# A change to a kernel

A Trainium2 kernel in raw Bass. Each change is traced through the code before it is run; then its result is given, and at the end why.

## The inputs

From the reference program:

~~~python
kernel_name = 'mk_audio_tower_d1_tok_audfeat512_r4_6cce78'
~~~

The reference program's inputs, by name, type and shape:

~~~text
x: float32 [64, 750, 128]
L0_tok_W: float32 [128, 2048]
L0_tok_b: float32 [128]
L0_attn_gamma: float32 [128]
L0_attn_beta: float32 [128]
L0_attn_wq1: float32 [512, 128]
L0_attn_wqd: float32 [512, 3]
L0_attn_wk1: float32 [512, 128]
L0_attn_wkd: float32 [512, 3]
L0_attn_wv1: float32 [512, 128]
L0_attn_wvd: float32 [512, 3]
L0_attn_wout: float32 [128, 512]
L0_ffn_gate_weight: float32 [16, 128]
L0_ffn_w1: float32 [16, 512, 128]
L0_ffn_w2: float32 [16, 128, 512]
~~~

## The kernel

This version passes the check below. Parts that the changes do not touch are left out, as marked.

~~~python
from contextlib import ExitStack
import concourse.bass as bass
from concourse import mybir
F32 = mybir.dt.float32
BF16 = mybir.dt.bfloat16
I32 = mybir.dt.int32
U32 = mybir.dt.uint32
ALU = mybir.AluOpType
ACT = mybir.ActivationFunctionType
AXX = mybir.AxisListType.X
B, T, D = 64, 750, 128
P, S = 16, 8
NT = 93
MR = NT + 1
H, DH = 8, 64
E, F = 16, 512
EPS = 1e-5
GB = 4
NG = B // GB
GT = GB * NT
QB = H * DH // 128
NBLK = 3 * QB
CAP = B * NT + 128
ROWS = E * CAP + 128
NTILE = (2 * B * NT + E * 127) // 128
FB = F // 128
ESTRIDE = 32
C_IOTA, C_BASE, C_TILE, C_BLK, C_REP, C_END = 0, E, 2 * E, 2 * E + 1, 2 * E + 1 + GB, 2 * E + 1 + GB + 128
def build(nc, x, w_tok, b_tok, gamma, beta, wq, wk, wv, cq, ck, cv, w_out, w_gate, w1, w2,
          c_ident, c_bias, c_tri, c_misc, out):
    rows = nc.dram_tensor("expert_rows", [ROWS, D], F32, kind="Internal").ap()
    ctx = ExitStack()
    with ctx:
        def sb(name, shape, dt=F32):
            return ctx.enter_context(nc.sbuf_tensor(name, shape, dt))
        def sem(name):
            return ctx.enter_context(nc.semaphore(name))
# ... lines 38 to 47 left out
        ident = sb("ident", [128, 128])
# ... lines 49 to 56 left out
        tokT = sb("tokT", [D, GT])
        resid = sb("resid", [NT, B * D])
        stat = sb("stat", [NT, GB, 6])
        mv = sb("mv", [NT, GB, 2])
        veps = sb("veps", [NT, GB])
        rstd = sb("rstd", [NT, GB])
        xn = sb("xn", [NT, GB, D])
# ... lines 64 to 69 left out
        prob = sb("prob", [NT, 2, 4, NT])
        probT = sb("probT", [NT, 2, 4, NT])
        rden = sb("rden", [NT, 2, 4])
        attn = sb("attn", [NT, H * DH])
        attnT = sb("attnT", [128, QB, NT])
        stat2 = sb("stat2", [NT, GB, 6])
        mv2 = sb("mv2", [NT, GB, 2])
        veps2 = sb("veps2", [NT, GB])
        rstd2 = sb("rstd2", [NT, GB])
        hn = [sb(f"hn{u}", [NT, GB, D]) for u in range(2)]
        hnT = sb("hnT", [D, GT])
# ... lines 81 to 87 left out
        egap = sb("egap", [NT, GB])
        wts = sb("wts", [NT, 2, GB])
        wden = sb("wden", [NT, GB])
# ... lines 91 to 103 left out
        NX, NO = 4, 4
# ... lines 105 to 122 left out
        ps = [ctx.enter_context(nc.psum_tensor(f"ps{i}", [128, 512], F32)) for i in range(3)]
        psTok, psP = ps[0], ps[1:3]
        psS = ctx.enter_context(nc.psum_tensor("psS", [128, 2, 512], F32))
        psO = ctx.enter_context(nc.psum_tensor("psO", [128, 2, 512], F32))
        psV = ctx.enter_context(nc.psum_tensor("psV", [128, 512], F32))
# ... lines 128 to 130 left out
        psHn = psO[:, 1, 0:GT]
# ... lines 132 to 141 left out
        tok_mm, tok_evac, tok_tr, res_evac = sem("tok_mm"), sem("tok_evac"), sem("tok_tr"), sem("res_evac")
        ln_stat, ln_mv, ln_veps, ln_rstd, xn_ready = (
            sem("ln_stat"), sem("ln_mv"), sem("ln_veps"), sem("ln_rstd"), sem("xn_ready"))
        xnT_tr, xnT_evac = sem("xnT_tr"), sem("xnT_evac")
        proj_mm, tap2_done, tap1_done, conv_done = (
            sem("proj_mm"), sem("tap2_done"), sem("tap1_done"), sem("conv_done"))
        v_tr, v_evac, s_mm, max_done, shift_done, exp_done = (
            sem("v_tr"), sem("v_evac"), sem("s_mm"), sem("max_done"), sem("shift_done"), sem("exp_done"))
        p_tr, p_evac, pv_mm, den_done, norm_done = (
            sem("p_tr"), sem("p_evac"), sem("pv_mm"), sem("den_done"), sem("norm_done"))
        a_tr, a_evac, out_mm, res_add = sem("a_tr"), sem("a_evac"), sem("out_mm"), sem("res_add")
        ln2_stat, ln2_mv, ln2_veps, ln2_rstd, hn_ready = (
            sem("ln2_stat"), sem("ln2_mv"), sem("ln2_veps"), sem("ln2_rstd"), sem("hn_ready"))
        hnT_tr, hnT_evac, gate_mm, logit_copy, top_done, topi_done, idxf_done = (
            sem("hnT_tr"), sem("hnT_evac"), sem("gate_mm"), sem("logit_copy"), sem("top_done"),
            sem("topi_done"), sem("idxf_done"))
        hot_done, mask_done, gap_done, egap_done, wden_done, w0_done, w1_done = (
            sem("hot_done"), sem("mask_done"), sem("gap_done"), sem("egap_done"), sem("wden_done"),
            sem("w0_done"), sem("w1_done"))
        rank_mm, pos_done, base_done, sel_done, slotf_done, slot_done, wsel_done, rw_done = (
            sem("rank_mm"), sem("pos_done"), sem("base_done"), sem("sel_done"), sem("slotf_done"), sem("slot_done"),
            sem("wsel_done"), sem("rw_done"))
        rwT_tr, rwT_evac = sem("rwT_tr"), sem("rwT_evac")
        scattered = sem("scattered")
        dve_step, tcol_ready, table_mm, table_ready, tail_ready, tails_out = (
            sem("dve_step"), sem("tcol_ready"), sem("table_mm"), sem("table_ready"), sem("tail_ready"), sem("tails_out"))
        xs_in = [sem(f"xs_in{k}") for k in range(NX)]
        xs_tr, xs_evac, up_mm, silu_done, sum_mm = (
            sem("xs_tr"), sem("xs_evac"), sem("up_mm"), sem("silu_done"), sem("sum_mm"))
        w_ready, tile_sum, part_tr, part_evac, mean_ready, down_mm, y_evac, y_rep, ymix_ready = (
# ... lines 172 to 176 left out
        def heads(psum, width):
            return psum[:NT, :, 0:4 * width].rearrange("p a (h c) -> p a h c", c=width)
        def wait(eng, s, value):
            if isinstance(value, int) and value <= 0:
                return
            eng.wait_ge(s, value)
        passed = sem("passed")
        def wait_apart(eng, s, value):
            wait(eng, s, value)
            if not isinstance(value, int):
                eng.sem_inc(passed, 1)
        class Stage:
            def __init__(self, on):
                self.tok, self.norm, self.proj, self.attn, self.gate, self.scat = on
                self.last = self.gate
        def stages(t):
            return Stage([0 <= t - k < NG for k in range(6)])
        FULL = Stage([True] * 6)
        LOOP_FROM, LOOP_PAIRS = 6, (NG - 6) // 2
        LAST_T = NG + 4
        def run(eng, step):
            for t in range(LOOP_FROM):
                step(t, t % 2, stages(t))
            with eng.Fori(0, LOOP_PAIRS) as r:
                for t in range(LOOP_FROM, LOOP_FROM + 2):
                    step(r * 2 + t, t % 2, FULL)
            for t in range(LOOP_FROM + 2 * LOOP_PAIRS, LAST_T + 1):
                step(t, t % 2, stages(t))
        PROJ = {(s, half_): (3 * s,) if half_ == 0 else (3 * s + 1, 3 * s + 2) for s in range(GB) for half_ in range(2)}
        def tails(eng, first):
            for e in range(first, E, 2):
                start = eng.value_load(taili[0:1, e:e + 1], min_val=0, max_val=E * CAP)
                eng.dma_start(rows[bass.ds(start, 128), :], zeros[:, :]).then_inc(tails_out, 16)
        block = ctx.enter_context(nc.Block())
        @block.sync
        def _(sp):
            sp.dma_start(xbuf[0][:].rearrange("p b r m -> p (b r m)"), x[:, bass.ds(0, GB * S * MR)]).then_inc(x_in[0], 16)
            sp.dma_start(xbuf[1][:].rearrange("p b r m -> p (b r m)"), x[:, bass.ds(GB * S * MR, GB * S * MR)]).then_inc(x_in[1], 16)
            for dst, src in ((wqkv[:, 0:QB, :], wq), (wqkv[:, QB:2 * QB, :], wk), (wqkv[:, 2 * QB:, :], wv),
                             (taps[:, 0:QB, :], cq), (taps[:, QB:2 * QB, :], ck), (taps[:, 2 * QB:, :], cv),
                             (wout[:, :, :], w_out), (wgate[:, :], w_gate)):
                sp.dma_start(dst, src).then_inc(proj_w_in, 16)
            with sp.Fori(0, (NG - 2) // 2) as r:
                for u in range(2):
                    sp.wait_ge(tok_mm, r * 2 + (u + 1))
                    sp.dma_start(xbuf[u][:].rearrange("p b r m -> p (b r m)"),
                                 x[:, bass.ds((r * 2 + (u + 2)) * (GB * S * MR), GB * S * MR)]).then_inc(x_in[u], 16)
            sp.wait_ge(tok_mm, NG)
            for u in range(2):
                sp.dma_start(w2s[2 + u], w2[:, 2 + u, :, :]).then_inc(late_w_in, 16)
            sp.wait_ge(zeros_ready, 1)
            sp.dma_start(rows[E * CAP:ROWS, :], zeros[:, :]).then_inc(zero_tile_out, 16)
            sp.wait_ge(tail_ready, 1)
            tails(sp, 0)
            sp.wait_ge(table_ready, 1)
            sp.wait_ge(scattered, 16 * 2 * B)
            sp.wait_ge(zero_tile_out, 16)
            sp.wait_ge(tails_out, 16 * E)
            def fetch(i, k):
                start = sp.value_load(tab[0:1, bass.ds(i, 1)], min_val=0, max_val=E * CAP)
                wait(sp, xs_tr, i - (NX - 1))
                sp.dma_start(xs[k][:, :], rows[bass.ds(start, 128), :]).then_inc(xs_in[k], 16)
            for k in range(NX):
                fetch(k, k)
# ... lines 241 to 243 left out
            with sp.Fori(0, NG // NO) as r:
                for u in range(NO):
                    sp.wait_ge(out_add, r * NO + (u + 1))
                    sp.dma_start(out[bass.ds((r * NO + u) * GB, GB), :, :].rearrange("b t d -> t b d"),
                                 osb[u][:, :].rearrange("t (b d) -> t b d", d=D)).then_inc(out_done[u], 16)
            for u in range(NO):
                sp.wait_ge(out_done[u], 16 * (NG // NO))
        @block.tensor
        def _(pe):
            pe.wait_ge(tok_w_in, 16)
            pe.wait_ge(small_in, 16 * 7)
            def tok_taps(t, u, first, count):
                if first == 0:
                    wait(pe, x_in[u], (t - u) * 8 + 16)
                    wait(pe, tok_evac, t)
                for p in range(first, first + count):
                    r, m = p % S, p // S
                    mm = nc.tensor.matmul(psTok[:, 0:GT], wtok[:, p, :], xbuf[u][:, :, r, m:m + NT],
                                          start=(p == 0), stop=(p == P - 1))
                if first + count == P:
                    mm.then_inc(tok_mm, 1)
            def proj(t, u, f, k):
                if k == 0:
                    wait(pe, xnT_evac, t - 1)
                    if isinstance(t, int) and t == 2:
                        pe.wait_ge(proj_w_in, 16 * 8)
                if k == 1 and f.norm:
                    wait(pe, res_evac, t)
                if k == 4 and f.norm:
                    wait(pe, xnT_evac, t)
                wait(pe, conv_done, (t - 2) * NBLK + (k - 1))
                nc.tensor.matmul(psP[(k + 1) % 2][:, 0:GT], wqkv[:, k, :], xnT[u][:, :], start=True,
                                 stop=True).then_inc(proj_mm, 1)
            def step(t, u, f):
                for s in range(GB):
                    n = (t - 3) * GB + s
                    prev = f.attn and s > 0 or f.last and s == 0
                    if prev:
                        pe.wait_ge(exp_done, n)
                        for a in range(2):
                            for hh in range(4):
# ... lines 285 to 287 left out
                    if f.attn:
                        if s == 0:
                            pe.wait_ge(conv_done, (t - 2) * NBLK)
                        wait(pe, a_evac, n - 1)
                        for j in range(QB):
                            mm = nc.tensor.transpose(psV[:NT, j * 128:(j + 1) * 128],
                                                     qkv[1 - u][:, 2 * QB + j, s, :], ident[:, :])
                        mm.then_inc(v_tr, 1)
                    if f.tok:
                        tok_taps(t, u, 4 * s, 2)
                    if f.attn:
                        if s == 0 and isinstance(t, int) and t == 3:
                            pe.wait_ge(bias_cast, 3)
                        wait(pe, p_evac, n * 2)
                        for a in range(2):
                            nc.tensor.matmul(psS[:NT, a, 0:4 * NT], ident16[:NT, :NT], bias[:, a, :],
# ... lines 304 to 311 left out
                    if prev:
                        pe.wait_ge(p_evac, n * 2)
                        pe.wait_ge(v_evac, n)
                        wait(pe, norm_done, n - 1)
                        wait(pe, res_add, n - 1)
                        if f.gate and s == 2:
                            wait(pe, hnT_evac, t - 3)
                        if f.gate and s == 3:
                            wait(pe, logit_copy, t - 3)
                        if f.scat and s == 0:
                            wait(pe, pos_done, t - 4)
                        for h in range(H):
                            mm = nc.tensor.matmul(psO[:NT, h // 4, (h % 4) * (DH + 1):(h % 4 + 1) * (DH + 1)],
                                                  probT[:, h % 2, h // 2, :], vrow[(s + 1) % 2][:, h, :],
                                                  start=True, stop=True)
                        mm.then_inc(pv_mm, 1)
                    if f.tok:
                        tok_taps(t, u, 4 * s + 2, 1)
                    if f.norm and s == 0:
                        wait(pe, tok_evac, t)
                        wait(pe, conv_done, (t - 2) * NBLK)
                        for b in range(GB):
                            mm = nc.tensor.transpose(psP[0][:NT, b * D:(b + 1) * D], tokT[:, b * NT:(b + 1) * NT],
                                                     ident[:, :])
                        mm.then_inc(tok_tr, 1)
                    if f.norm and s == 1:
                        wait(pe, xn_ready, t)
                        wait(pe, conv_done, (t - 2) * NBLK + 3)
                        for b in range(GB):
                            mm = nc.tensor.transpose(psP[1][:, b * NT:(b + 1) * NT], xn[:, b, :], ident[:NT, :NT])
                        mm.then_inc(xnT_tr, 1)
                    if f.proj:
                        for k in PROJ.get((s, 0), ()):
                            proj(t, u, f, k)
                    if f.attn and prev:
                        pe.wait_ge(v_evac, n + 1)
                    if f.scat and s == 0:
                        wait(pe, rw_done, t - 4)
                        wait(pe, a_evac, n - 1 if prev else B)
                        mm = nc.tensor.transpose(psRT, rw[:, :, :].rearrange("p b e -> p (b e)"),
                                                 ident[:NT, :NT])
                        if not prev:
                            mm.then_inc(rwT_tr, 1)
                    if prev:
                        pe.wait_ge(norm_done, n)
                        for j in range(QB):
                            mm = nc.tensor.transpose(psV[:, j * NT:(j + 1) * NT], attn[:, j * 128:(j + 1) * 128],
                                                     ident[:NT, :NT])
                        mm.then_inc(a_tr, 1)
                    if f.tok:
                        tok_taps(t, u, 4 * s + 3, 1)
                    if f.gate and s == 1:
                        wait(pe, hn_ready, t - 3)
                        for b in range(GB):
                            mm = nc.tensor.transpose(psHn[:, b * NT:(b + 1) * NT], hn[u][:, b, :],
                                                     ident[:NT, :NT])
                        mm.then_inc(hnT_tr, 1)
                    if f.gate and s == 2:
                        wait(pe, hnT_evac, t - 3)
                        for b in range(GB):
                            mm = nc.tensor.matmul(psGate[:, b * E:(b + 1) * E], hnT[:, b * NT:(b + 1) * NT],
                                                  wgate[:, :], start=True, stop=True)
                        mm.then_inc(gate_mm, 1)
# ... lines 375 to 379 left out
                            nc.tensor.matmul(psRank[:, (b + 1) * E:].rearrange("p (b e) -> p b e", e=E), ones16[:, :NT], later,
                                             start=False, stop=(b == GB - 2))
                        for b in range(GB):
                            mm = nc.tensor.matmul(psTot, ones16[:, :], mask[:, b * E:(b + 1) * E],
                                                  start=(b == 0), stop=(b == GB - 1))
                        mm.then_inc(rank_mm, 1)
                    if f.proj:
                        for k in PROJ.get((s, 1), ()):
                            proj(t, u, f, k)
                    if prev:
                        pe.wait_ge(a_evac, n)
                        if f.gate and s == 3:
                            wait(pe, base_done, t - 3)
                        for j in range(QB):
                            mm = nc.tensor.matmul(psWout, attnT[:, j, :], wout[:, j, :],
# ... lines 395 to 403 left out
            def turn(i, k, first=False):
                pe.wait_ge(xs_in[k], (i - k) * (16 // NX) + 16)
                if not first:
                    pe.wait_ge(xs_evac, i - 1)
                nc.tensor.transpose(psS[:, k % 2, 0:128], xs[k][:, :], ident[:, :]).then_inc(xs_tr, 1)
            def up(i, k, first=False):
                pe.wait_ge(w_ready, i + 1)
                pe.wait_ge(xs_evac, i + 1)
                if not first:
                    pe.wait_ge(silu_done, i - 1)
                for j in range(FB):
                    mm = nc.tensor.matmul(psO[:, k % 2, j * 128:(j + 1) * 128], wtile[k % 2][:, j * 128:(j + 1) * 128],
                                          xsT[k % 2][:, :], start=True, stop=True)
                mm.then_inc(up_mm, 1)
# ... lines 418 to 453 left out
            def mix(g, u):
                pe.wait_ge(rstage_done, g + 1)
                wait(pe, out_add, g - (NO - 1))
                nc.tensor.matmul(psOut[u], rstage[u][:, :], ymix[:, :, :].rearrange("p b d -> p (b d)"),
                                 start=True, stop=True).then_inc(mix_mm, 1)
# ... lines 459 to 464 left out
        def _(ac):
            ac.dma_start(wtok[:, :, :], w_tok).then_inc(tok_w_in, 16)
            for dst, src in ((btok[:, :], b_tok), (ident[:, :], c_ident), (gam[:, :], gamma), (bet[:, :], beta),
                             (bias32[:, :], c_bias), (tri32[:, :], c_tri), (misc[:, :], c_misc)):
                ac.dma_start(dst, src).then_inc(small_in, 16)
            ac.wait_ge(small_in, 16 * 7)
            def tap2(t, u, k):
                wait(ac, proj_mm, (t - 2) * NBLK + (k + 1))
                if k == 0 and isinstance(t, int) and t == 2:
                    ac.wait_ge(taps_ready, 1)
                nc.scalar.activation(qkv[u][:, k, :, :], psP[(k + 1) % 2][:, 0:GT].rearrange("p (b n) -> p b n", n=NT),
                                     ACT.Copy, scale=taps[:, k, 2:3]).then_inc(tap2_done, 1)
            def step(t, u, f):
                for s in range(GB):
                    n = (t - 3) * GB + s
                    prev = f.attn and s > 0 or f.last and s == 0
                    if prev:
                        wait(ac, pv_mm, n - 1)
                        for a in range(2):
                            ac.wait_ge(p_tr, n * 2 - 1 + a)
                            nc.scalar.activation(probT[:, a, :, :].rearrange("p h n -> p (h n)"),
                                                 psS[:NT, a, 0:4 * NT], ACT.Copy).then_inc(p_evac, 1)
                    if f.attn:
                        ac.wait_ge(v_tr, n + 1)
                        wait(ac, pv_mm, n - 1)
                        if isinstance(t, int) and t == 3 and s == 0:
                            ac.wait_ge(vones_ready, 2)
                        nc.scalar.activation(vrow[s % 2][:, :, 0:DH],
                                             psV[:NT, :].rearrange("p (h d) -> p h d", d=DH), ACT.Copy)\
                            .then_inc(v_evac, 1)
                    if f.norm and s == 0:
                        wait(ac, tok_tr, t)
                        nc.scalar.activation(resid[:, bass.ds((t - 1) * (GB * D), GB * D)], psP[0][:NT, :],
                                             ACT.Copy).then_inc(res_evac, 1)
                    if f.norm and s == 1:
                        wait(ac, xnT_tr, t)
                        nc.scalar.activation(xnT[1 - u][:, :], psP[1][:, 0:GT], ACT.Identity, bias=bet[:, 0:1],
                                             scale=gam[:, 0:1]).then_inc(xnT_evac, 1)
                    if f.proj:
                        for k in PROJ.get((s, 0), ()):
                            tap2(t, u, k)
                    if f.scat and s == 0:
                        if prev:
                            ac.wait_ge(a_tr, n)
                        else:
                            ac.wait_ge(rwT_tr, 1)
                        nc.scalar.activation(rwT[:, bass.ds((t - 5) * NT, NT)], psRT, ACT.Copy).then_inc(rwT_evac, 1)
                    if prev:
                        ac.wait_ge(a_tr, n)
                        wait(ac, out_mm, n - 1)
                        nc.scalar.activation(attnT[:, :, :].rearrange("p j n -> p (j n)"), psV[:, 0:GT],
                                             ACT.Copy).then_inc(a_evac, 1)
                    if f.attn:
                        ac.wait_ge(shift_done, n + 1)
                        flat = prob[:, :, :, :].rearrange("p a h n -> p (a h n)")
                        nc.scalar.activation(flat, flat, ACT.Exp).then_inc(exp_done, 1)
                    if f.gate and s == 1:
                        wait(ac, hnT_tr, t - 3)
                        nc.scalar.activation(hnT[:, :], psHn, ACT.Copy).then_inc(hnT_evac, 1)
                    if f.gate and s == 2:
                        wait(ac, gap_done, t - 3)
                        nc.scalar.activation(egap[:, :], gap[:, :], ACT.Exp).then_inc(egap_done, 1)
                    if f.proj:
                        for k in PROJ.get((s, 1), ()):
                            tap2(t, u, k)
                    if f.tok and s == GB - 1:
                        wait(ac, tok_mm, t + 1)
                        wait(ac, tok_tr, t)
                        nc.scalar.activation(tokT[:, :], psTok[:, 0:GT], ACT.Identity,
                                             bias=btok[:, 0:1]).then_inc(tok_evac, 1)
            run(ac, step)
            ac.wait_ge(tail_ready, 1)
            tails(ac, 1)
            def silu(i, k, first=False):
                ac.wait_ge(up_mm, i + 1)
                if not first:
                    ac.wait_ge(tile_sum, i - 1)
                nc.scalar.activation(act[k][:, :], psO[:, k, :], ACT.Silu).then_inc(silu_done, 1)
            def xs_copy(i, k, first=False):
                ac.wait_ge(xs_tr, i + 1)
                if not first:
                    ac.wait_ge(up_mm, i - 1)
                nc.scalar.activation(xsT[k][:, :], psS[:, k, 0:128], ACT.Copy).then_inc(xs_evac, 1)
            xs_copy(0, 0, True)
            xs_copy(1, 1, True)
# ... lines 550 to 559 left out
            def stage(g, u):
                wait(ac, mix_mm, g - (NO - 1))
                nc.scalar.activation(rstage[u][:, :], rwT[:, bass.ds(g * NT, NT)], ACT.Copy).then_inc(rstage_done, 1)
# ... lines 563 to 569 left out
        def _(dve):
# ... lines 571 to 577 left out
            nc.vector.tensor_scalar(taps[:, 0:QB, :], taps[:, 0:QB, :], float(DH) ** -0.5, None,
                                    ALU.mult).then_inc(taps_ready, 1)
            dve.wait_ge(taps_ready, 1)
            dve.wait_ge(rwzero_ready, 1)
            dve.wait_ge(consts_ready, 1)
            def conv(t, u, k):
                src = psP[(k + 1) % 2][:, 0:GT].rearrange("p (b n) -> p b n", n=NT)
                dst = qkv[u][:, k, :, :]
                wait(dve, tap2_done, (t - 2) * NBLK + (k + 1))
                nc.vector.scalar_tensor_tensor(dst[:, :, 1:NT], src[:, :, 0:NT - 1], taps[:, k, 1:2], dst[:, :, 1:NT],
                                               ALU.mult, ALU.add).then_inc(tap1_done, 1)
                wait(dve, tap1_done, (t - 2) * NBLK + (k + 1))
                nc.vector.scalar_tensor_tensor(dst[:, :, 2:NT], src[:, :, 0:NT - 2], taps[:, k, 0:1], dst[:, :, 2:NT],
                                               ALU.mult, ALU.add).then_inc(conv_done, 1)
            def norm(g, src, stat, mv, dst, s_stat, s_mv, s_rstd, rstd, s_done):
                for b in range(GB):
                    i = nc.vector.bn_stats(stat[:, b, :], src(b))
                i.then_inc(s_stat, 1)
                wait_apart(dve, s_stat, g + 1)
                for b in range(GB):
                    i = nc.vector.bn_aggr(mv[:, b, :], stat[:, b, :])
                i.then_inc(s_mv, 1)
                wait(dve, s_rstd, g + 1)
                for b in range(GB):
                    i = nc.vector.tensor_scalar(dst[:, b, :], src(b), mv[:, b, 0:1], rstd[:, b:b + 1],
                                                ALU.subtract, ALU.mult)
                i.then_inc(s_done, 1)
            def step(t, u, f):
                for s in range(GB):
                    n = (t - 3) * GB + s
                    prev = f.attn and s > 0 or f.last and s == 0
                    if f.attn:
                        dve.wait_ge(s_mm, n + 1)
                        nc.vector.tensor_reduce(rmax[:, :, :], heads(psS, NT), AXX, ALU.max).then_inc(max_done, 1)
                        dve.wait_ge(max_done, n + 1)
                        wait(dve, p_tr, n * 2)
                        nc.vector.tensor_tensor(prob[:, :, :, :], heads(psS, NT),
                                                rmax[:, :, :].unsqueeze(3).broadcast_to([NT, 2, 4, NT]),
                                                ALU.subtract).then_inc(shift_done, 1)
                    if prev:
                        o = heads(psO, DH + 1)
                        dve.wait_ge(pv_mm, n)
                        nc.vector.reciprocal(rden[:, :, :], o[:, :, :, DH]).then_inc(den_done, 1)
                        dve.wait_ge(den_done, n)
                        wait(dve, a_tr, n - 1)
                        nc.vector.tensor_tensor(attn[:, :].rearrange("p (a h d) -> p a h d", a=2, d=DH),
                                                o[:, :, :, 0:DH],
                                                rden[:, :, :].unsqueeze(3).broadcast_to([NT, 2, 4, DH]),
                                                ALU.mult).then_inc(norm_done, 1)
                    if f.norm and s == 0:
                        wait(dve, res_evac, t)
                        norm(t - 1, lambda b: resid[:, bass.ds((t - 1) * (GB * D) + b * D, D)], stat, mv, xn,
                             ln_stat, ln_mv, ln_rstd, rstd, xn_ready)
                    if f.gate and s == 1:
                        wait(dve, res_add, (t - 3) * GB)
                        wait(dve, scattered, (t - 5) * (16 * 2 * GB))
                        norm(t - 4, lambda b: resid[:, bass.ds((t - 4) * (GB * D) + b * D, D)], stat2, mv2, hn[u],
                             ln2_stat, ln2_mv, ln2_rstd, rstd2, hn_ready)
                    if f.gate and s == 2:
                        route(t - 4)
                    if f.gate and s == 3:
                        place(t - 4, u)
                    if f.proj:
                        for half_ in range(2):
                            for k in PROJ.get((s, half_), ()):
                                conv(t, u, k)
                    if prev:
                        dve.wait_ge(out_mm, n)
                        res = resid[:, bass.ds((n - 1) * D, D)]
                        nc.vector.tensor_tensor(res, psWout, res, ALU.add).then_inc(res_add, 1)
            def route(g):
                wait(dve, gate_mm, g + 1)
                nc.vector.tensor_copy(logit[:, :, :].rearrange("p b e -> p (b e)"), psGate).then_inc(logit_copy, 1)
                wait_apart(dve, logit_copy, g + 1)
                for b in range(GB):
                    i = nc.vector.max(top[:, b, :], logit[:, b, :])
                i.then_inc(top_done, 1)
                wait_apart(dve, top_done, g + 1)
                for b in range(GB):
                    i = nc.vector.max_index(topi[:, b, :], top[:, b, :], logit[:, b, :])
                i.then_inc(topi_done, 1)
                nc.vector.tensor_tensor(gap[:, :], top[:, :, 1], top[:, :, 0], ALU.subtract).then_inc(gap_done, 1)
                wait(dve, topi_done, g + 1)
                nc.vector.tensor_copy(idxf[:, :, :], topi[:, :, 0:2].rearrange("p b k -> p k b")).then_inc(idxf_done, 1)
                wait(dve, idxf_done, g + 1)
                nc.vector.tensor_tensor(hot[:, :, :], iota.unsqueeze(1).broadcast_to([NT, 2 * GB, E]),
                                        idxf[:, :, :].rearrange("p k b -> p (k b)").unsqueeze(2)
                                        .broadcast_to([NT, 2 * GB, E]), ALU.is_equal).then_inc(hot_done, 1)
                wait(dve, hot_done, g + 1)
                nc.vector.tensor_tensor(mask[:, :].rearrange("p (b e) -> p b e", e=E), hot[:, 0:GB, :],
                                        hot[:, GB:, :], ALU.add).then_inc(mask_done, 1)
            def place(g, u):
                wait(dve, egap_done, g + 1)
                nc.vector.tensor_scalar(wden[:, :], egap[:, :], 1.0, None, ALU.add).then_inc(wden_done, 1)
                wait(dve, rank_mm, g + 1)
                was = base[u]
                nc.vector.tensor_tensor(pos[:, :].rearrange("p (b e) -> p b e", e=E),
                                        psRank.rearrange("p (b e) -> p b e", e=E),
                                        was[:NT, :].unsqueeze(1).broadcast_to([NT, GB, E]), ALU.add)\
                    .then_inc(pos_done, 1)
                nc.vector.tensor_tensor(base[1 - u][:, :], was[:, :], psTot, ALU.add).then_inc(base_done, 1)
                wait(dve, wden_done, g + 1)
                nc.vector.reciprocal(wts[:, 0, :], wden[:, :]).then_inc(w0_done, 1)
                wait(dve, pos_done, g + 1)
                nc.vector.tensor_tensor(sel[:, :, :].rearrange("p (k b) e -> p k (b e)", k=2),
                                        hot[:, :, :].rearrange("p (k b) e -> p k (b e)", k=2),
                                        pos[:, :].unsqueeze(1).broadcast_to([NT, 2, GB * E]), ALU.mult)\
                    .then_inc(sel_done, 1)
                wait(dve, w0_done, g + 1)
                nc.vector.tensor_tensor(wts[:, 1, :], egap[:, :], wts[:, 0, :], ALU.mult).then_inc(w1_done, 1)
                wait(dve, sel_done, g + 1)
                nc.vector.tensor_reduce(slotf[:, :], sel[:, :, :], AXX, ALU.add).then_inc(slotf_done, 1)
                wait(dve, w1_done, g + 1)
                nc.vector.tensor_tensor(wsel[:, :, :], hot[:, :, :],
                                        wts[:, :, :].rearrange("p k b -> p (k b)").unsqueeze(2)
                                        .broadcast_to([NT, 2 * GB, E]), ALU.mult).then_inc(wsel_done, 1)
                wait(dve, slotf_done, g + 1)
                nc.vector.tensor_copy(slot[u][:, :], slotf[:, :]).then_inc(slot_done, 1)
                wait(dve, wsel_done, g + 1)
                wait(dve, rwT_evac, g)
                nc.vector.tensor_tensor(rw[:, :, 0:E], wsel[:, 0:GB, :], wsel[:, GB:, :], ALU.add).then_inc(rw_done, 1)
                wait(dve, base_done, g + 1)
            run(dve, step)
            steps = [0]
            def link(ins):
                steps[0] += 1
                ins.then_inc(dve_step, 1)
                dve.wait_ge(dve_step, steps[0])
# ... lines 706 to 730 left out
            def tile_total(i, k):
                wait_apart(dve, silu_done, i + 1)
                nc.vector.tensor_reduce(part[:, bass.ds(i, 1), :].rearrange("p i j -> p (i j)"),
                                        act[k][:, :].rearrange("p (j n) -> p j n", n=128), AXX, ALU.add)\
                    .then_inc(tile_sum, 1)
# ... lines 736 to 750 left out
            def finish(g, u, first=False):
                dve.wait_ge(mix_mm, g + 1)
                if not first:
                    dve.wait_ge(out_done[u], (g - u) * (16 // NO))
                nc.vector.tensor_tensor(osb[u][:, :], psOut[u], resid[:, bass.ds(g * (GB * D), GB * D)],
                                        ALU.add).then_inc(out_add, 1)
# ... lines 757 to 762 left out
        def _(pool):
            pool.wait_ge(small_in, 16 * 7)
            nc.gpsimd.tensor_copy(bias[:, :, :].rearrange("p a n -> p (a n)"), bias32[:, :]).then_inc(bias_cast, 1)
            nc.gpsimd.tensor_copy(ident16[:, :], ident[:, :]).then_inc(bias_cast, 1)
            nc.gpsimd.tensor_copy(tri[:, :], tri32[:, :]).then_inc(bias_cast, 1)
            nc.gpsimd.memset(ones16[:, :], 1.0).then_inc(bias_cast, 1)
# ... lines 769 to 772 left out
            def step(t, u, f):
                if f.norm:
                    wait_apart(pool, ln_mv, t)
                    nc.gpsimd.tensor_scalar(veps[:, :], mv[:, :, 1], 1.0 + EPS, EPS * EPS, ALU.mult, ALU.add)\
                        .then_inc(ln_veps, 1)
                    wait(pool, ln_veps, t)
                    nc.gpsimd.tensor_tensor(rstd[:, :], veps[:, :], half[:, :], ALU.pow).then_inc(ln_rstd, 1)
                if f.gate:
                    wait_apart(pool, ln2_mv, t - 3)
                    nc.gpsimd.tensor_scalar(veps2[:, :], mv2[:, :, 1], 1.0, EPS, ALU.mult, ALU.add)\
                        .then_inc(ln2_veps, 1)
                    wait(pool, ln2_veps, t - 3)
                    nc.gpsimd.tensor_tensor(rstd2[:, :], veps2[:, :], half[:, :], ALU.pow).then_inc(ln2_rstd, 1)
                if f.scat:
                    scatter(t - 5, u)
            def scatter(g, u):
                wait_apart(pool, slot_done, g + 1)
                for k in range(2):
                    for b in range(GB):
                        c = k * GB + b
                        nc.gpsimd.indirect_dma_start(
                            rows, bass.IndirectOffsetOnAxis(slot[1 - u][:, c:c + 1], 0), hn[1 - u][:, b, :], None)\
                            .then_inc(scattered, 16)
            run(pool, step)
            def expert(i, k):
                at = pool.value_load(tab[0:1, bass.ds(i + 128, 1)], min_val=0, max_val=(E - 1) * F)
                if not isinstance(i, int):
                    wait_apart(pool, up_mm, i - 1)
                nc.gpsimd.tensor_copy(wtile[k][:, :], w1s[:, bass.ds(at, F)]).then_inc(w_ready, 1)
            pool.wait_ge(table_ready, 1)
            pool.wait_ge(expert_w_in, 32)
# ... lines 804 to 809 left out
def kernel(**inputs):
# ... lines 811 to 816 left out
    def w(name):
        return np.asarray(inputs[name])
    def blocks(a):
        return a.T.reshape(D, QB, 128)
    def tapcols(a):
        return a.reshape(QB, 128, 3).transpose(1, 0, 2)
# ... lines 823 to 849 left out
    for name, a in data.items():
        a = np.ascontiguousarray(a)
        arrays[f"in_{name}"] = a
        args.append(nc.dram_tensor(f"in_{name}", a.shape, mybir.dt.from_np(a.dtype), kind="ExternalInput").ap())
    args.append(nc.dram_tensor("out_0", (B, NT, D), F32, kind="ExternalOutput").ap())
# ... lines 855 to 858 left out
~~~

## The check

Each version is built for the chip and then run in the instruction-level simulator with its race detector on. The run must end, and the outputs must be finite and agree with the reference within bounds. A version can fail by a data race, a semaphore race, a deadlock, NaN or inf, wrong values, a read of memory that it has not written, or a refusal by the build. The simulator fills memory that was never written with NaN and refuses most reads of bytes that still belong to an earlier tile.

## Change 1, to the kernel above

~~~diff
--- before.py
+++ after.py
@@ -202,7 +202,6 @@
                     step(r * 2 + t, t % 2, FULL)
             for t in range(LOOP_FROM + 2 * LOOP_PAIRS, LAST_T + 1):
                 step(t, t % 2, stages(t))
-        PROJ = {(s, half_): (3 * s,) if half_ == 0 else (3 * s + 1, 3 * s + 2) for s in range(GB) for half_ in range(2)}
         def tails(eng, first):
             for e in range(first, E, 2):
                 start = eng.value_load(taili[0:1, e:e + 1], min_val=0, max_val=E * CAP)
@@ -293,8 +292,30 @@
                             mm = nc.tensor.transpose(psV[:NT, j * 128:(j + 1) * 128],
                                                      qkv[1 - u][:, 2 * QB + j, s, :], ident[:, :])
                         mm.then_inc(v_tr, 1)
+                    if f.proj:
+                        proj(t, u, f, 3 * s)
+                    if f.norm and s == 0:
+                        wait(pe, tok_evac, t)
+                        wait(pe, conv_done, (t - 2) * NBLK)
+                        for b in range(GB):
+                            mm = nc.tensor.transpose(psP[0][:NT, b * D:(b + 1) * D], tokT[:, b * NT:(b + 1) * NT],
+                                                     ident[:, :])
+                        mm.then_inc(tok_tr, 1)
+                    if f.norm and s == 1:
+                        wait(pe, xn_ready, t)
+                        wait(pe, conv_done, (t - 2) * NBLK + 3)
+                        for b in range(GB):
+                            mm = nc.tensor.transpose(psP[1][:, b * NT:(b + 1) * NT], xn[:, b, :], ident[:NT, :NT])
+                        mm.then_inc(xnT_tr, 1)
+                    if f.gate and s == 2:
+                        wait(pe, hn_ready, t - 3)
+                        wait(pe, norm_done, n - 1 if f.attn else B)
+                        for b in range(GB):
+                            mm = nc.tensor.transpose(psHn[:, b * NT:(b + 1) * NT], hn[u][:, b, :],
+                                                     ident[:NT, :NT])
+                        mm.then_inc(hnT_tr, 1)
                     if f.tok:
-                        tok_taps(t, u, 4 * s, 2)
+                        tok_taps(t, u, 4 * s, 1)
                     if f.attn:
                         if s == 0 and isinstance(t, int) and t == 3:
                             pe.wait_ge(bias_cast, 3)
@@ -325,24 +346,10 @@
                                                   probT[:, h % 2, h // 2, :], vrow[(s + 1) % 2][:, h, :],
                                                   start=True, stop=True)
                         mm.then_inc(pv_mm, 1)
+                    if f.proj:
+                        proj(t, u, f, 3 * s + 1)
                     if f.tok:
-                        tok_taps(t, u, 4 * s + 2, 1)
-                    if f.norm and s == 0:
-                        wait(pe, tok_evac, t)
-                        wait(pe, conv_done, (t - 2) * NBLK)
-                        for b in range(GB):
-                            mm = nc.tensor.transpose(psP[0][:NT, b * D:(b + 1) * D], tokT[:, b * NT:(b + 1) * NT],
-                                                     ident[:, :])
-                        mm.then_inc(tok_tr, 1)
-                    if f.norm and s == 1:
-                        wait(pe, xn_ready, t)
-                        wait(pe, conv_done, (t - 2) * NBLK + 3)
-                        for b in range(GB):
-                            mm = nc.tensor.transpose(psP[1][:, b * NT:(b + 1) * NT], xn[:, b, :], ident[:NT, :NT])
-                        mm.then_inc(xnT_tr, 1)
-                    if f.proj:
-                        for k in PROJ.get((s, 0), ()):
-                            proj(t, u, f, k)
+                        tok_taps(t, u, 4 * s + 1, 2)
                     if f.attn and prev:
                         pe.wait_ge(v_evac, n + 1)
                     if f.scat and s == 0:
@@ -358,14 +365,6 @@
                             mm = nc.tensor.transpose(psV[:, j * NT:(j + 1) * NT], attn[:, j * 128:(j + 1) * 128],
                                                      ident[:NT, :NT])
                         mm.then_inc(a_tr, 1)
-                    if f.tok:
-                        tok_taps(t, u, 4 * s + 3, 1)
-                    if f.gate and s == 1:
-                        wait(pe, hn_ready, t - 3)
-                        for b in range(GB):
-                            mm = nc.tensor.transpose(psHn[:, b * NT:(b + 1) * NT], hn[u][:, b, :],
-                                                     ident[:NT, :NT])
-                        mm.then_inc(hnT_tr, 1)
                     if f.gate and s == 2:
                         wait(pe, hnT_evac, t - 3)
                         for b in range(GB):
@@ -383,9 +382,10 @@
                             mm = nc.tensor.matmul(psTot, ones16[:, :], mask[:, b * E:(b + 1) * E],
                                                   start=(b == 0), stop=(b == GB - 1))
                         mm.then_inc(rank_mm, 1)
+                    if f.tok:
+                        tok_taps(t, u, 4 * s + 3, 1)
                     if f.proj:
-                        for k in PROJ.get((s, 1), ()):
-                            proj(t, u, f, k)
+                        proj(t, u, f, 3 * s + 2)
                     if prev:
                         pe.wait_ge(a_evac, n)
                         if f.gate and s == 3:
@@ -492,6 +492,8 @@
                         nc.scalar.activation(vrow[s % 2][:, :, 0:DH],
                                              psV[:NT, :].rearrange("p (h d) -> p h d", d=DH), ACT.Copy)\
                             .then_inc(v_evac, 1)
+                    if f.proj:
+                        tap2(t, u, 3 * s)
                     if f.norm and s == 0:
                         wait(ac, tok_tr, t)
                         nc.scalar.activation(resid[:, bass.ds((t - 1) * (GB * D), GB * D)], psP[0][:NT, :],
@@ -500,9 +502,15 @@
                         wait(ac, xnT_tr, t)
                         nc.scalar.activation(xnT[1 - u][:, :], psP[1][:, 0:GT], ACT.Identity, bias=bet[:, 0:1],
                                              scale=gam[:, 0:1]).then_inc(xnT_evac, 1)
+                    if f.gate and s == 2:
+                        wait(ac, hnT_tr, t - 3)
+                        nc.scalar.activation(hnT[:, :], psHn, ACT.Copy).then_inc(hnT_evac, 1)
                     if f.proj:
-                        for k in PROJ.get((s, 0), ()):
-                            tap2(t, u, k)
+                        tap2(t, u, 3 * s + 1)
+                    if f.attn:
+                        ac.wait_ge(shift_done, n + 1)
+                        flat = prob[:, :, :, :].rearrange("p a h n -> p (a h n)")
+                        nc.scalar.activation(flat, flat, ACT.Exp).then_inc(exp_done, 1)
                     if f.scat and s == 0:
                         if prev:
                             ac.wait_ge(a_tr, n)
@@ -514,19 +522,11 @@
                         wait(ac, out_mm, n - 1)
                         nc.scalar.activation(attnT[:, :, :].rearrange("p j n -> p (j n)"), psV[:, 0:GT],
                                              ACT.Copy).then_inc(a_evac, 1)
-                    if f.attn:
-                        ac.wait_ge(shift_done, n + 1)
-                        flat = prob[:, :, :, :].rearrange("p a h n -> p (a h n)")
-                        nc.scalar.activation(flat, flat, ACT.Exp).then_inc(exp_done, 1)
-                    if f.gate and s == 1:
-                        wait(ac, hnT_tr, t - 3)
-                        nc.scalar.activation(hnT[:, :], psHn, ACT.Copy).then_inc(hnT_evac, 1)
-                    if f.gate and s == 2:
+                    if f.gate and s == 3:
                         wait(ac, gap_done, t - 3)
                         nc.scalar.activation(egap[:, :], gap[:, :], ACT.Exp).then_inc(egap_done, 1)
                     if f.proj:
-                        for k in PROJ.get((s, 1), ()):
-                            tap2(t, u, k)
+                        tap2(t, u, 3 * s + 2)
                     if f.tok and s == GB - 1:
                         wait(ac, tok_mm, t + 1)
                         wait(ac, tok_tr, t)
@@ -589,23 +589,33 @@
                 wait(dve, tap1_done, (t - 2) * NBLK + (k + 1))
                 nc.vector.scalar_tensor_tensor(dst[:, :, 2:NT], src[:, :, 0:NT - 2], taps[:, k, 0:1], dst[:, :, 2:NT],
                                                ALU.mult, ALU.add).then_inc(conv_done, 1)
-            def norm(g, src, stat, mv, dst, s_stat, s_mv, s_rstd, rstd, s_done):
+            def stats(g, stat, mv, s_stat, s_mv):
                 for b in range(GB):
-                    i = nc.vector.bn_stats(stat[:, b, :], src(b))
+                    i = nc.vector.bn_stats(stat[:, b, :], resid[:, bass.ds(g * (GB * D) + b * D, D)])
                 i.then_inc(s_stat, 1)
                 wait_apart(dve, s_stat, g + 1)
                 for b in range(GB):
                     i = nc.vector.bn_aggr(mv[:, b, :], stat[:, b, :])
                 i.then_inc(s_mv, 1)
+            def normalise(g, mv, rstd, dst, s_rstd, s_done):
                 wait(dve, s_rstd, g + 1)
                 for b in range(GB):
-                    i = nc.vector.tensor_scalar(dst[:, b, :], src(b), mv[:, b, 0:1], rstd[:, b:b + 1],
-                                                ALU.subtract, ALU.mult)
+                    i = nc.vector.tensor_scalar(dst[:, b, :], resid[:, bass.ds(g * (GB * D) + b * D, D)],
+                                                mv[:, b, 0:1], rstd[:, b:b + 1], ALU.subtract, ALU.mult)
                 i.then_inc(s_done, 1)
             def step(t, u, f):
                 for s in range(GB):
                     n = (t - 3) * GB + s
                     prev = f.attn and s > 0 or f.last and s == 0
+                    if f.proj:
+                        conv(t, u, 3 * s)
+                    if f.scat and s == 0:
+                        place(t - 5, 1 - u)
+                    if f.gate and s == 1:
+                        wait(dve, res_add, (t - 3) * GB)
+                        stats(t - 4, stat2, mv2, ln2_stat, ln2_mv)
+                    if f.gate and s == 3:
+                        choose(t - 4)
                     if f.attn:
                         dve.wait_ge(s_mm, n + 1)
                         nc.vector.tensor_reduce(rmax[:, :, :], heads(psS, NT), AXX, ALU.max).then_inc(max_done, 1)
@@ -626,21 +636,20 @@
                                                 ALU.mult).then_inc(norm_done, 1)
                     if f.norm and s == 0:
                         wait(dve, res_evac, t)
-                        norm(t - 1, lambda b: resid[:, bass.ds((t - 1) * (GB * D) + b * D, D)], stat, mv, xn,
-                             ln_stat, ln_mv, ln_rstd, rstd, xn_ready)
+                        stats(t - 1, stat, mv, ln_stat, ln_mv)
+                    if f.proj:
+                        conv(t, u, 3 * s + 1)
                     if f.gate and s == 1:
-                        wait(dve, res_add, (t - 3) * GB)
                         wait(dve, scattered, (t - 5) * (16 * 2 * GB))
-                        norm(t - 4, lambda b: resid[:, bass.ds((t - 4) * (GB * D) + b * D, D)], stat2, mv2, hn[u],
-                             ln2_stat, ln2_mv, ln2_rstd, rstd2, hn_ready)
+                        normalise(t - 4, mv2, rstd2, hn[u], ln2_rstd, hn_ready)
+                    if f.gate and s == 3:
+                        rank(t - 4, u)
+                    if f.proj:
+                        conv(t, u, 3 * s + 2)
+                    if f.norm and s == 0:
+                        normalise(t - 1, mv, rstd, xn, ln_rstd, xn_ready)
                     if f.gate and s == 2:
                         route(t - 4)
-                    if f.gate and s == 3:
-                        place(t - 4, u)
-                    if f.proj:
-                        for half_ in range(2):
-                            for k in PROJ.get((s, half_), ()):
-                                conv(t, u, k)
                     if prev:
                         dve.wait_ge(out_mm, n)
                         res = resid[:, bass.ds((n - 1) * D, D)]
@@ -657,6 +666,7 @@
                     i = nc.vector.max_index(topi[:, b, :], top[:, b, :], logit[:, b, :])
                 i.then_inc(topi_done, 1)
                 nc.vector.tensor_tensor(gap[:, :], top[:, :, 1], top[:, :, 0], ALU.subtract).then_inc(gap_done, 1)
+            def choose(g):
                 wait(dve, topi_done, g + 1)
                 nc.vector.tensor_copy(idxf[:, :, :], topi[:, :, 0:2].rearrange("p b k -> p k b")).then_inc(idxf_done, 1)
                 wait(dve, idxf_done, g + 1)
@@ -666,9 +676,7 @@
                 wait(dve, hot_done, g + 1)
                 nc.vector.tensor_tensor(mask[:, :].rearrange("p (b e) -> p b e", e=E), hot[:, 0:GB, :],
                                         hot[:, GB:, :], ALU.add).then_inc(mask_done, 1)
-            def place(g, u):
-                wait(dve, egap_done, g + 1)
-                nc.vector.tensor_scalar(wden[:, :], egap[:, :], 1.0, None, ALU.add).then_inc(wden_done, 1)
+            def rank(g, u):
                 wait(dve, rank_mm, g + 1)
                 was = base[u]
                 nc.vector.tensor_tensor(pos[:, :].rearrange("p (b e) -> p b e", e=E),
@@ -676,6 +684,9 @@
                                         was[:NT, :].unsqueeze(1).broadcast_to([NT, GB, E]), ALU.add)\
                     .then_inc(pos_done, 1)
                 nc.vector.tensor_tensor(base[1 - u][:, :], was[:, :], psTot, ALU.add).then_inc(base_done, 1)
+            def place(g, u):
+                wait(dve, egap_done, g + 1)
+                nc.vector.tensor_scalar(wden[:, :], egap[:, :], 1.0, None, ALU.add).then_inc(wden_done, 1)
                 wait(dve, wden_done, g + 1)
                 nc.vector.reciprocal(wts[:, 0, :], wden[:, :]).then_inc(w0_done, 1)
                 wait(dve, pos_done, g + 1)
~~~

### Trace

1. The diff in order.
   - PROJ is removed. PE, ACT and DVE now do block 3s, then 3s+1, then 3s+2 in slot s (psP, `proj_mm`, `tap2_done`, `conv_done`).
   - PE: the `tokT` and `xn` transposes move earlier in slots 0 and 1. The hnT transposes into `psHn` move from slot 1 to before PV in slot 2, with a new wait on `norm_done`. The taps are split 1, 2, 1.
   - ACT: Exp moves before the rwT and attnT copies. The hnT copy moves to slot 2, `egap` to slot 3.
   - DVE: `norm` splits into `stats` and `normalise`, `route` into `route` and `choose`, `place` into `rank` and `place`. `place` moves to slot 0 of the next step, as `place(t - 5, 1 - u)`.

2. Could psP be overwritten early? Block k uses `psP[(k + 1) % 2]` and waits for `conv_done` at (t-2)*12+k-1, so block k-2 is finished. In slot 0, block 0 takes psP[1]. The tok transposes take psP[0] after `conv_done` (t-2)*12, and block 1 waits `res_evac` t. In slot 1, block 3 takes psP[0]. The xn transposes take psP[1] after count +3, which covers block 2, and block 4 waits `xnT_evac` t. Each reuse has its wait.

3. Taps: 4s, then 4s+1 and 4s+2, then 4s+3. For s=3 that is 12, 13, 14, 15, so `first + count == P` holds once and `tok_mm` rises once per step. `xnT[1-u]` is written after `xnT_tr`, which PE issues after the previous step's projections; matmuls complete in program order.

4. Does any cycle form in a middle slot? PE: proj(3s), scores, PV, proj(3s+1), attn transposes, proj(3s+2), out. ACT: p_evac, v_evac, tap2(3s), tap2(3s+1), Exp, attnT, tap2(3s+2). DVE: conv(3s), max and shift, norm_done, conv(3s+1), conv(3s+2), res_add. PV needs p_evac and v_evac, both early on ACT. tap2(3s+1) needs proj(3s+1), after PV. Exp needs the shift, which needs only `s_mm` and `p_tr`. `a_tr` needs `norm_done` n, which DVE issues before conv(3s+1). No edge points backwards.

5. hnT transposes in slot 2: `psHn = psO[:, 1, 0:GT]`. The last PV there was count n-1, read by DVE up to `norm_done` n-1, which is awaited. At t=19, attn is false and B=64 equals the only PV's n=(19-3)*4. The following PV waits `hnT_evac` t-3.

6. The new hnT position precedes the `res_add` n-1 wait. Could DVE's read of psWout meet these writes in one bank? The psWout line is left out. In the passing version slot 1 wrote psHn and then issued the Wout matmul with no `hnT_evac` wait, while ACT could still be reading psHn. A shared bank would already have been a conflict there, so psWout appears to sit outside psO bank 1. No finding rests here.

7. Routing split. At t=6 (u=0), slot 2 routes g=2 after `gate_mm` 3. Slot 3 chooses, then `rank(2, 0)` reads base[0] and writes base[1]. The rank matmul's condition is left out (partly left out: kernel, step), but its output's waits, `base_done` at s=3 and `pos_done` at the next s=0, place it in slot 3. At t=7 `place(2, 0)` writes slot[0], and pool's scatter(2, 1) reads slot[0]. `hot`, `pos`, `egap` and `wts` are not rewritten before place has read them. `rwT_evac` g was reached a step earlier. Last: place(15) at t=20 still precedes scatter(15).

8. `mv` and `rstd`: stats, then pool's pow, then normalise on `ln_rstd`. The next stats comes a step later. `xn` is made at the end of slot 0 and used in slot 1, so PE's `xn_ready` t is met.

9. The `scattered` semaphore. Old order on DVE, slot 1: `wait(dve, scattered, (t - 5) * (16 * 2 * GB))`, then norm, whose bn_aggr increments `ln2_mv`. Pool in step t does `wait_apart(pool, ln2_mv, t - 3)` before `scatter(t - 5, u)`. So scatter(t-5) could not be issued until DVE had seen scatters 0..t-6 complete. At the wait, only those increments could exist.

10. New order: `stats(t - 4, ...)` increments `ln2_mv` at the start of slot 1. The max, shift, reciprocal, attention product and conv(4) follow, and only then comes the `scattered` wait. Does anything else hold scatter(t-5) back? Its own wait is `slot_done` g+1 = t-4, made in slot 0 of step t by place. Pool never waits on `scattered`. DVE's last wait on it, in step t-1, was (t-6)*128 and covers scatters up to t-7.

11. Numbers at t=6. DVE will wait for 128, meant to be the eight DMAs of scatter(0), issued by pool at step 5. Pool at step 6 sees `ln2_mv` 3 from stats(2), computes rstd2, sees `slot_done` 2 and issues scatter(1), eight more DMAs each adding 16 to the same semaphore. DVE can still be before its wait. Then 128 can be made of part of scatter(0) and part of scatter(1). At t=10 the same holds for 640 with scatters 4 and 5. At t=19 the target is 1792 with scatters 13 and 14.

12. Are the two groups ordered by their queue? The Trainium skill's DMA page says two DMAs through one engine are not ordered in completion, and that a wait on a semaphore shared by two DMAs in flight can pass before the first has landed. It asks for one semaphore per slot in flight. Issue order on pool therefore does not close it.

13. The consequence is in `normalise(t - 4, mv2, rstd2, hn[u], ...)`: hn[u] is what scatter(t-6) reads (step t-1 used `hn[1 - u]`, the same parity). If the wait passes early, DVE overwrites a DMA's source. That hazard exists only because the wait is ambiguous, so the semaphore race is the primary form.

14. Slot tiles: place(g) writes slot[1-u], last read by scatter(g-2). DVE's wait in step g+4 was to cover scatters up to g-2, so it inherits the same weakness and adds no separate one.

15. Weighing: order, banks, parities and deadlock close as far as the lines are printed. The removed ordering between the `scattered` wait and `ln2_mv` does not: increments of two scatter groups can meet one wait from the first loop trip on. The race detector should report a semaphore race on `scattered`, with the data race on `hn` behind it. Doubt remains only over whether the checker treats same-queue DMA increments as ordered.

Verdict before the run: it fails with a semaphore race (chance of passing: 17 in 100).

### Result

The version failed with a semaphore race.

~~~text
SemaphoreRace: DVE (I-4796) waits for semaphore $173 scattered >= 128, which can be met by Pool (I-5905) (incremented it to 16), Pool (I-5908) (incremented it to 32), Pool (I-5911) (incremented it to 48), Pool (I-5914) (incremented it to 64), Pool (I-5917) (incremented it to 80), Pool (I-5920) (incremented it to 96), Pool (I-5923) (incremented it to 112), Pool (I-5926) (incremented it to 128) and also by Pool (I-5954) (incremented it to 144), Pool (I-5957) (incremented it to 160), Pool (I-5960) (incremented it to 176), Pool (I-5963) (incremented it to 192), Pool (I-5966) (incremented it to 208), Pool (I-5969) (incremented it to 224), Pool (I-5972) (incremented it to 240), Pool (I-5975) (incremented it to 256): on hardware the wait may pass after either.
~~~

## Trying a fix

Steps 9 to 11 found it. The DVE wait for `scattered` >= 128 counts the eight increments to 128 (I-5926), scatter(0), while those to 144 through 256, scatter(1), are no longer held back, since `stats` raises `ln2_mv` first. The wait can go back before that increment.

~~~diff
--- before.py
+++ after.py
@@ -614,4 +614,5 @@
                     if f.gate and s == 1:
                         wait(dve, res_add, (t - 3) * GB)
+                        wait(dve, scattered, (t - 5) * (16 * 2 * GB))
                         stats(t - 4, stat2, mv2, ln2_stat, ln2_mv)
                     if f.gate and s == 3:
@@ -641,5 +642,4 @@
                         conv(t, u, 3 * s + 1)
                     if f.gate and s == 1:
-                        wait(dve, scattered, (t - 5) * (16 * 2 * GB))
                         normalise(t - 4, mv2, rstd2, hn[u], ln2_rstd, hn_ready)
                     if f.gate and s == 3:
~~~

Pool needs `ln2_mv` t-3 before scatter(t-5), so its increments now follow the DVE wait. The awaited scatter(t-6) was issued in Pool's step t-1 from values DVE had already made, so no cycle forms. At t=20 scatter(15) needs `slot_done` 16, raised after the last such wait. The hn and slot reuse stays covered. The remaining risk is a second fault hidden behind the first, likely at a PSUM bank whose layout is left out. Chance of passing: 85 in 100.

The patched version passed the check.

The run confirms that putting the `scattered` wait back before `stats` closes the race, with the rest of the change kept; the patched version was not run on a chip. This cures the fault. It gives up the chance for `stats`, Pool's work on `rstd2` and the DVE work up to `conv(t, u, 3 * s + 1)` to overlap unfinished scatters. A Pool wait for scatter(t-6) before `scatter(t - 5, u)` is another place, untried.

## Why change 1 failed

The Trainium skill's DMA page gives the rule: a DMA's completion increments come from engines that finish independently, so DMAs in flight that share a semaphore can fill each other's count. Before the change, the wait stood ahead of `norm`, whose `bn_aggr` raises `ln2_mv`, so Pool could not issue the next group. A chip could be harmed (not run): `normalise` may overwrite `hn[0]` while scatter(0) reads it.

The trace in hindsight. The forecast before the first run was right, by the real cause. Steps 9 to 11 decided it, and they hold: the old order of wait and `ln2_mv`, the new order, and the numbers at t=6. Recounted, 640 at t=10 and 1792 at t=19 also hold. Step 6 (psWout) and part of step 7 (the rank matmul's condition) rested on left-out lines. The result settles the doubt in step 15: the checker does not treat these same-queue DMA increments as ordered. The second hazards, `hn` in step 13 and the slot tiles in step 14, are gone in the patched version: at t=6 only scatter(0), the last reader of both `hn[0]` and `slot[0]`, can have met the wait.

To carry over. When a wait on a shared DMA semaphore is moved behind an increment that lets the issuing engine go on, check whether the next group of DMAs can now be issued before the counted ones have completed. If it can, put the wait back before that increment, make the issuing engine wait for the counted DMAs before it issues the next group, or give each buffer in flight its own semaphore.
